# A change to a kernel

A Trainium2 kernel in Tile for eight cores. Each change is traced through the code before it is run; then its result is given, and at the end why.

## The inputs

From the reference program:

~~~python
kernel_name = 'mk_adj_resnorm_d2_adj_r2_b83687'
~~~

The reference program's inputs, by name, type and shape, before any split over the cores:

~~~text
x: bfloat16 [16, 512, 128]
adj: bfloat16 [16, 512, 512]
L0_gnn_w_se: bfloat16 [3, 128]
L0_gnn_b_se: bfloat16 [3]
L0_gnn_conv1_w: bfloat16 [128, 128, 1]
L0_gnn_bn1_g: bfloat16 [128]
L0_gnn_bn1_b: bfloat16 [128]
L0_gnn_bn1_m: bfloat16 [128]
L0_gnn_bn1_v: bfloat16 [128]
L0_gnn_conv2_w: bfloat16 [128, 128, 17]
L0_gnn_bn2_g: bfloat16 [128]
L0_gnn_bn2_b: bfloat16 [128]
L0_gnn_bn2_m: bfloat16 [128]
L0_gnn_bn2_v: bfloat16 [128]
L0_gnn_w_msg: bfloat16 [128, 128]
L0_gnn_b_msg: bfloat16 [128]
L0_gnn_w_ih: bfloat16 [384, 256]
L0_gnn_b_ih: bfloat16 [384]
L0_gnn_w_hh: bfloat16 [384, 128]
L0_gnn_b_hh: bfloat16 [384]
L1_gnn_W: bfloat16 [128, 128]
L1_gnn_bW: bfloat16 [128]
L1_gnn_wai: bfloat16 [1, 128]
L1_gnn_bai: bfloat16 [1]
L1_gnn_waj: bfloat16 [1, 128]
L1_gnn_baj: bfloat16 [1]
~~~

## The kernel

This version passes the check below.

~~~python
import concourse.tile as tile
from concourse import bass, mybir
from concourse.libnrt import ArmIdentity, fabric_of
AF = mybir.ActivationFunctionType
OP = mybir.AluOpType
ET = mybir.EngineType
BF = mybir.dt.bfloat16
F32 = mybir.dt.float32
F32R = mybir.dt.float32r
ALL = ("core_a", "core_b", "hbm")
NB, N, D, TAPS, PAD = 2, 512, 128, 17, 8
MASK_NEG, SINK_NEG = -9000000000000000.0, -1000000000.0
def input_shard_spec():
    return {"x": (ALL, None, None), "adj": (ALL, None, None)}
class Bank:
    def __init__(self, shape, dt, name):
        self.shape, self.dt, self.name = shape, dt, name
        self.users, self.ap, self.spare = 0, None, 0
class Step:
    def __init__(self, ways, reads, writes, bias, lag):
        self.tilt, self.hold, self.pick = 0, 0, -1
        self.ways, self.reads, self.writes, self.bias, self.lag = ways, reads, writes, bias, lag
        self.eng, self.cost, self.fn = ways[0]
        self.deps, self.succ = {}, []
        self.banks = [k for k in reads if isinstance(k, Bank)]
class Plan:
    LAT = {("PE", "PE"): 0, ("V", "V"): 127, ("A", "A"): 142, ("G", "G"): 98, ("G", "V"): 80, ("V", "G"): 190, ("V", "A"): 128,
           ("A", "V"): 152, ("A", "G"): 70, ("V", "PE"): 150}
    def __init__(self):
        self.steps, self.seen_w, self.seen_r, self.bias = [], {}, {}, 0
    def add(self, ways, reads=(), writes=(), lag=0):
        s = Step(ways, list(reads), list(writes), self.bias, lag)
        for k in s.reads:
            for w in self.seen_w.get(k, ()):
                s.deps[w] = True
        for k in s.writes:
            for r in self.seen_r.get(k, ()):
                s.deps[r] = True
            if isinstance(k, Bank):
                for w in self.seen_w.get(k, ()):
                    s.deps[w] = True
        for k in s.reads:
            self.seen_r.setdefault(k, []).append(s)
        for k in s.writes:
            if isinstance(k, Bank):
                self.seen_w[k] = [s]
                self.seen_r[k] = []
            else:
                self.seen_w.setdefault(k, []).append(s)
        for k in set(s.reads + s.writes):
            if isinstance(k, Bank):
                k.users += 1
        s.deps.pop(s, None)
        self.steps.append(s)
        return s
    def lat(self, a, b):
        return a.lag + self.LAT.get((a, b), 200 if a == "PE" else 170 if b == "PE" else 140)
    def order(self, arrivals, engine_free):
        steps = self.steps
        for s in steps:
            s.succ = []
        for s in steps:
            for d in s.deps:
                d.succ.append(s)
        for s in reversed(steps):
            s.rank = s.cost + max([s.lag + self.LAT.get((s.eng, t.eng), 150) + t.rank for t in s.succ], default=0)
        for s in steps:
            s.prio = s.rank + s.bias + s.tilt
            s.at = {}
            s.base = max([arrivals[k] for k in s.reads if k in arrivals], default=0)
            s.left = len(s.deps)
        left = {}
        for s in steps:
            for k in set(s.reads + s.writes):
                if isinstance(k, Bank):
                    left[k] = left.get(k, 0) + 1
        free_at, banks, where, ticks, reader = dict(engine_free), [0] * 8, {}, {}, {}
        todo = [s for s in steps if not s.left]
        out, end_all = [], 0
        while todo:
            best = None
            for s in todo:
                need = [k for k in s.writes if isinstance(k, Bank) and k not in where]
                t0 = 0
                if need:
                    ok = [b for b in banks if b is not None]
                    if len(ok) <= max(k.spare for k in need):
                        continue
                    t0 = min(ok)
                way = None
                for w in s.ways if s.pick < 0 else s.ways[s.pick:s.pick + 1]:
                    t = max(t0, s.base, s.at.get(w[0], 0), free_at[w[0]])
                    for k in s.banks:
                        if k in reader and reader[k][0] != w[0]:
                            t = max(t, reader[k][1] + 140)
                    if way is None or t + w[1] < way[0] + way[1][1]:
                        way = (t, w)
                key = (way[0] + s.hold, -s.prio)
                if best is None or key < best[0]:
                    best = (key, s, need, way)
            assert best, "no bank can be freed"
            _, s, need, (t, w) = best
            got = []
            for k in need:
                i = min((b, i) for i, b in enumerate(banks) if b is not None)[1]
                banks[i] = None
                where[k] = i
                got.append((k, i))
            cost = w[1]
            if w[0] == "PE":
                tick = int((t + 1906) // 3413)
                cost *= 1.0 if ticks.get(tick - 1, 0) > 1570 else 1.62
                ticks[tick] = ticks.get(tick, 0) + w[1]
            end = t + cost
            free_at[w[0]] = end
            for k in s.banks:
                if k not in reader or reader[k][1] < end:
                    reader[k] = (w[0], end)
            end_all = max(end_all, end)
            out.append((s, w, t, got))
            todo.remove(s)
            for u in s.succ:
                for x in u.ways:
                    u.at[x[0]] = max(u.at.get(x[0], 0), end + s.lag + self.LAT.get((w[0], x[0]), 200 if w[0] == "PE" else 170 if x[0] == "PE" else 140))
                u.left -= 1
                if not u.left:
                    todo.append(u)
            for k in set(s.reads + s.writes):
                if isinstance(k, Bank):
                    left[k] -= 1
                    if not left[k]:
                        banks[where[k]] = end + 190
        assert len(out) == len(steps), "unplaced steps"
        return end_all, out
    def emit(self, order, alloc):
        for s, w, t, got in order:
            for k, i in got:
                k.ap = alloc(k, i)
            w[2]()
GH = "nmpT{}"
YH = "n{}"
GATE = (0, 1)
ONE_S = (1, 1)
ADD_X = (1, 1)
ADD_M = (1, 1)
FORM = "BA"
TILT = []
HOLD = []
PICK = []
GATHERS = [[(0, 4)], [(0, 2), (2, 4)]]
def kernel(tc, ins, outs):
    nc = tc.nc
    V, S, T, G = nc.vector, nc.scalar, nc.tensor, nc.gpsimd
    out = outs[0]
    PIECES = 3
    with tc.sbuf_pool(name="const", bufs=1) as cp, tc.psum_pool(name="banks", bufs=1) as pp:
        def const(shape, dt, name):
            return cp.tile(shape, dt, name=name)
        land = const([128, 8, NB, 512], BF, "land")
        with tc.collective(replica_groups=[list(range(8))], shared_outs=[land[:]], sems=PIECES) as cc, \
                tc.manual_schedule():
            body(tc, nc, V, S, T, G, ins, out, const, pp, land, cc)
def body(tc, nc, V, S, T, G, ins, out, const, pp, land, cc):
    idle = const([128, 512], BF, "idle")
    V.memset(idle[:], 0.0)
    ident = const([128, 128], BF, "ident")
    ones = const([128, 128], BF, "ones")
    V.memset(ones[:], 1.0)
    G.affine_select(out=ident[:], in_=ones[:], compare_op=OP.is_equal, fill=0.0, base=0,
                    pattern=[[-1, 128]], channel_multiplier=1)
    xN = const([128, NB, 4, D], BF, "xN")
    wse = const([3, D], BF, "wse")
    vB = const([4, D], BF, "vB")
    vD = const([4, D], BF, "vD")
    vC = const([9, D], BF, "vC")
    c1N = const([128, D], BF, "c1N")
    c2N = const([128, D * TAPS], BF, "c2N")
    adjN = const([128, NB, 4, N], BF, "adjN")
    wihN = const([128, 3, 2 * D], BF, "wihN")
    whhN = const([128, 3, D], BF, "whhN")
    wmN = const([128, D], BF, "wmN")
    WN = const([128, D], BF, "WN")
    bmrow = const([128, D], BF, "bmrow")
    bab = const([128, 2], BF, "bab")
    V.memset(bmrow[:], 0.0)
    V.memset(bab[:], 0.0)
    ld = nc.sync.dma_start
    bnv = ["bn1_v", "bn2_v", "bn1_g", "bn2_g", "bn1_m", "bn2_m", "bn1_b", "bn2_b"]
    xv = ins["x"].rearrange("b (p j) d -> p b j d", j=4)
    def row(q, t, i, name):
        q(out=t[i:i + 1, :], in_=ins["L0_gnn_" + name][None, :])
    ld(out=xN[:, 0], in_=xv[:, 0])
    ld(out=wse[:], in_=ins["L0_gnn_w_se"][:, :])
    ld(out=xN[:, 1], in_=xv[:, 1])
    for i in range(3):
        row(ld, vB, i, bnv[i])
    row(G.dma_start, vB, 3, bnv[3])
    ld(out=c1N[:], in_=ins["L0_gnn_conv1_w"].rearrange("o i k -> o (i k)"))
    ld(out=adjN[:, 0], in_=ins["adj"][0].rearrange("(p j) m -> p j m", j=4))
    ld(out=wmN[:], in_=ins["L0_gnn_w_msg"][:, :])
    ld(out=bmrow[0:1], in_=ins["L0_gnn_b_msg"][None, :])
    ld(out=c2N[:], in_=ins["L0_gnn_conv2_w"].rearrange("o i k -> o (i k)"))
    ld(out=wihN[:], in_=ins["L0_gnn_w_ih"].rearrange("(g p) i -> p g i", p=128))
    ld(out=whhN[:], in_=ins["L0_gnn_w_hh"].rearrange("(g p) i -> p g i", p=128))
    ld(out=adjN[:, 1], in_=ins["adj"][1].rearrange("(p j) m -> p j m", j=4))
    ld(out=WN[:], in_=ins["L1_gnn_W"][:, :])
    for i in range(4):
        row(G.dma_start, vD, i, bnv[4 + i])
    nhalf = const([128, 4], F32, "nhalf")
    V.memset(nhalf[:], -0.5)
    warm = const([128, 4], F32, "warm")
    S.activation(warm[:], nhalf[:], AF.Exp)
    root = const([128, 2], BF, "root")
    V.memset(root[0:64], 0.07177734375 / 64)
    V.memset(root[64:128], ((4e-5 * D) ** 0.5 - 0.07177734375) / 64)
    sinkc = const([128, 1], F32, "sinkc")
    V.memset(sinkc[:], SINK_NEG)
    Wrep = const([128, 96], BF, "Wrep")
    V.memset(Wrep[:], 0.0)
    hpad = const([128, NB, N + 2 * PAD], BF, "hpad")
    V.memset(hpad[:, :, 0:PAD], 0.0)
    V.memset(hpad[:, :, N + PAD:], 0.0)
    zS = [const([128, 4, 129], BF, f"zS{b}") for b in range(NB)]
    R = [const([96, 512], F32R, f"R{b}") for b in range(NB)]
    L = [const([96, 512], F32R, f"L{b}") for b in range(NB)]
    for b in range(NB):
        V.memset(zS[b][:, :, 128:129], 1.0)
        if not b:
            V.memset(R[b][32:64].bitcast(F32), -1.0)
            V.memset(L[b][0:32].bitcast(F32), -1.0)
    cen = const([128, 128], BF, "cen")
    cenm = const([128, 128], BF, "cenm")
    plan = Plan()
    def dcost(n, x=1.0):
        return 65 + n / 0.96 / x
    def acost(n, aps=0, sb=0):
        return (93 if sb else 51) + 0.833 * n + 93 * aps
    def dve(n, fn, r, w, x=1.0):
        plan.add([("V", dcost(n, x), fn)], r, w)
    def act(n, fn, r, w, aps=0, sb=0):
        plan.add([("A", acost(n, aps, sb), fn)], r, w)
    def pool(cost, fn, r, w, lag=0):
        plan.add([("G", cost, fn)], r, w, lag)
    def pe(n, fn, r, w):
        plan.add([("PE", 0.514 * n, fn)], r, w)
    def evac(n, dst, src, r, w, x=1.0):
        plan.add([("V", dcost(n, x), lambda: V.tensor_copy(dst, src())), ("A", acost(n), lambda: S.copy(dst, src()))], r, w)
    def mm(bank, sub, lhsT, rhs, start, stop, n, r):
        pe(n, lambda: T.matmul(sub(bank.ap), lhsT=lhsT, rhs=rhs, start=start, stop=stop, skip_group_check=True),
           r, [bank])
    def load_vc():
        for k, (dst, src) in enumerate(((vC[0:3, :], ins["L0_gnn_b_ih"].rearrange("(g p) -> g p", p=128)),
                                        (vC[3:6, :], ins["L0_gnn_b_hh"].rearrange("(g p) -> g p", p=128)),
                                        (vC[6:7, :], ins["L1_gnn_wai"][:, :]), (vC[7:8, :], ins["L1_gnn_waj"][:, :]),
                                        (vC[8:9, :], ins["L1_gnn_bW"][None, :]), (bab[0:1, 0:1], ins["L1_gnn_bai"][None, :]),
                                        (bab[0:1, 1:2], ins["L1_gnn_baj"][None, :]))):
            pool(500, lambda dst=dst, src=src: G.dma_start(out=dst, in_=src), [], ["vC" if k < 5 else "bab"], 2000)
    def stay_warm():
        for k in range(4):
            p = Bank([128, 512], F32, f"warm{k}")
            p.spare = 2
            mm(p, whole, idle[:, 0:128], idle[:], True, True, 512, ["warm"])
    def warm_up():
        p = Bank([128, 512], F32, "warmps")
        for k in range(4):
            mm(p, whole, idle[:, 0:128], idle[:], True, True, 512, [])
    whole = lambda ap: ap[:]
    xT = [const([128, 512], BF, f"xT{b}") for b in range(NB)]
    msg = [const([128, 4, 128], BF, f"msg{b}") for b in range(NB)]
    wmT = const([128, 128], BF, "wmT")
    def tposes(bank, srcs, r, n=128, k=128):
        def go():
            for i, s in enumerate(srcs):
                T.transpose(bank.ap[:, i] if len(srcs) > 1 else bank.ap[:], s, ident[0:k, 0:k])
        pe(n * len(srcs), go, r, [bank])
    def x_front(b):
        p = Bank([128, 4, 128], BF, f"xTp{b}")
        tposes(p, [xN[:, b, j] for j in range(4)], [f"x{b}"])
        evac(512, xT[b][:], lambda: p.ap[:].rearrange("p j q -> p (j q)"), [p], [f"xT{b}"], 2)
    def wse_prep():
        p = Bank([128, 3], BF, "wsep")
        tposes(p, [wse[:]], ["wse"], 3, 3)
        dve(9, lambda: V.tensor_copy(Wrep[:].rearrange("c (k w) -> c k w", w=32)[:, :, 0:3],
                                     p.ap[:].unsqueeze(1).broadcast_to([128, 3, 3])), [p], ["Wrep"])
    def sim(b):
        p2 = Bank([96, 512], F32, f"SS{b}")
        if ONE_S[b]:
            p = p2
        else:
            p = Bank([64, 512], F32, f"S{b}")
            mm(p, whole, Wrep[:, 0:64], xT[b][:], True, True, 512, ["Wrep", f"xT{b}"])
        mm(p2, whole, Wrep[:], xT[b][:], True, True, 512, ["Wrep", f"xT{b}"])
        h = 0.5 ** 0.5
        act(512, lambda: S.activation(R[b][0:32], p.ap[0:32], AF.Square, scale=h), [p], [f"RL{b}"])
        act(512, lambda: S.activation(L[b][32:64], p.ap[32:64], AF.Square, scale=h), [p], [f"RL{b}"])
        evac(512, R[b][64:96], lambda: p2.ap[64:96], [p2], [f"RL{b}"])
        evac(512, L[b][64:96], lambda: p2.ap[64:96], [p2], [f"RL{b}"])
    def wm_prep():
        p = Bank([128, 128], BF, "wmp")
        tposes(p, [wmN[:]], ["wm"])
        evac(128, wmT[:], lambda: p.ap[:], [p], ["wmT"], 2)
    bmb = const([128, 128], BF, "bmb")
    def bm_prep():
        p = Bank([128, 128], F32, "bmp")
        mm(p, whole, ones[:], bmrow[:], True, True, 128, ["bm"])
        evac(128, bmb[:], lambda: p.ap[:], [p], ["bmb"])
    def message(b):
        p = Bank([128, 4, 128], F32, f"msgp{b}")
        def go():
            if not ADD_M[b]:
                T.matmul(p.ap[:], lhsT=ones[:], rhs=bmrow[:].unsqueeze(1).broadcast_to([128, 4, 128]),
                         start=True, stop=False, skip_group_check=True)
            for j in range(4):
                T.matmul(p.ap[:, j], lhsT=xT[b][:, 128 * j:128 * j + 128], rhs=wmT[:], start=(ADD_M[b] and j == 0),
                         stop=(j == 3), skip_group_check=True)
        if ADD_M[b]:
            pe(512, go, ["wmT", f"xT{b}"], [p])
            pre = const([128, 4, 128], BF, f"pre{b}")
            dve(512, lambda: V.tensor_tensor(pre[:], p.ap[:], bmb[:].unsqueeze(1).broadcast_to([128, 4, 128]), OP.add),
                [p, "bmb"], [f"pre{b}"])
            plan.add([("V", dcost(512, 4), lambda: V.tensor_scalar(msg[b][:], pre[:], 0.0, None, OP.max)),
                      ("A", acost(512, 0, 1), lambda: S.activation(msg[b][:], pre[:], AF.Relu))], [f"pre{b}"], [f"msg{b}"])
        else:
            pe(1044, go, ["bm", "wmT", f"xT{b}"], [p])
            plan.add([("A", acost(512), lambda: S.activation(msg[b][:], p.ap[:], AF.Relu)),
                      ("V", dcost(512), lambda: V.tensor_scalar(msg[b][:], p.ap[:], 0.0, None, OP.max))], [p], [f"msg{b}"])
    nmpT = [const([128, 512], BF, f"nmpT{b}") for b in range(NB)]
    def nmp(b):
        pn = Bank([128, 512], F32, f"pn{b}")
        for h in range(2):
            pa = Bank([128, 2, 4, 128], BF, f"pa{b}{h}")
            pa.spare = 3
            for i in range(2):
                def go(i=i, pa=pa, h=h):
                    for j in range(4):
                        T.transpose(pa.ap[:, i, j], adjN[:, b, j].rearrange("p (q k) -> p k q", k=4)[:, 2 * h + i],
                                    ident[:])
                pe(512, go, [f"adj{b}"], [pa])
            for i in range(2):
                jm = 2 * h + i
                p = Bank([128, 512], F32, f"pe{b}{jm}")
                p.spare = 1
                e = const([128, 512], BF, f"E{b}{jm}")
                a = const([128, 512], BF, f"A{b}{jm}")
                mm(p, whole, L[b][:, 128 * jm:128 * jm + 128], R[b][:], True, True, 512, [f"RL{b}"])
                act(512, lambda e=e, p=p: S.activation(e[:], p.ap[:], AF.Exp, scale=2.0), [p], [f"E{b}{jm}"])
                dve(512, lambda e=e, a=a, pa=pa, i=i: V.tensor_tensor(
                    a[:], e[:], pa.ap[:, i].rearrange("q j p -> q (j p)"), OP.mult), [f"E{b}{jm}", pa], [f"A{b}{jm}"], 2)
                mm(pn, whole, msg[b][:, jm], a[:], jm == 0, jm == 3, 512, [f"msg{b}", f"A{b}{jm}"])
        evac(512, nmpT[b][:], lambda: pn.ap[:], [pn], [f"nmpT{b}"])
    w1T = const([128, 128], BF, "w1T")
    w2T = const([128, TAPS, 128], BF, "w2T")
    sc = const([128, 2], F32, "sc")
    bi = const([128, 2], F32, "bi")
    tb = const([128, 2], F32, "tb")
    rs = const([128, 2], F32, "rs")
    rs2 = const([128, 2], F32, "rs2")
    cols = const([128, 4], F32, "cols")
    cold = const([128, 4], F32, "cold")
    dg2 = const([128, 128], BF, "dg2")
    def conv_prep():
        p = Bank([128, 4], BF, "vBp")
        tposes(p, [vB[:]], ["vB"], 4, 4)
        dve(8, lambda: V.tensor_copy(cols[:, 0:4], p.ap[:]), [p], ["cols"])
        dve(8, lambda: V.tensor_scalar(rs[:], cols[:, 0:2], 1e-5, None, OP.add), ["cols"], ["rs"])
        pool(664, lambda: G.tensor_tensor(rs2[:], rs[:], nhalf[:, 0:2], OP.pow), ["rs"], ["rs2"])
        dve(8, lambda: V.tensor_tensor(sc[:], cols[:, 2:4], rs2[:], OP.mult), ["rs2", "cols"], ["sc"])
        dve(128, lambda: V.tensor_scalar(dg2[:], ident[:], sc[:, 1:2], None, OP.mult), ["sc"], ["dg2"])
        pd = Bank([128, 4], BF, "vDp")
        tposes(pd, [vD[:]], ["vD"], 4, 4)
        dve(8, lambda: V.tensor_copy(cold[:], pd.ap[:]), [pd], ["cold"])
        dve(8, lambda: V.tensor_tensor(tb[:], cold[:, 0:2], sc[:], OP.mult), ["sc", "cold"], ["tb"])
        dve(8, lambda: V.tensor_tensor(bi[:], cold[:, 2:4], tb[:], OP.subtract), ["tb", "cold"], ["bi"])
        p1 = Bank([128, 128], BF, "w1p")
        tposes(p1, [c1N[:]], ["c1"])
        evac(128, w1T[:], lambda: p1.ap[:], [p1], ["w1T"], 2)
        c2v = c2N[:].rearrange("o (i k) -> o k i", k=TAPS)
        for k0 in range(0, TAPS, 4):
            kn = min(4, TAPS - k0)
            pw = Bank([128, 4, 128], F32, f"w2p{k0}")
            def go(p=pw, k0=k0, kn=kn):
                for k in range(kn):
                    T.matmul(p.ap[:, k], lhsT=c2v[:, k0 + k], rhs=dg2[:], start=(k == 0), stop=True,
                             skip_group_check=True)
            pe(128 * kn, go, ["c2", "dg2"], [pw])
            evac(128 * kn, w2T[:, k0:k0 + kn], lambda p=pw, kn=kn: p.ap[:, 0:kn], [pw], [f"w2T{k0 // 4}"])
    xcT = [const([128, 512], BF, f"xcT{b}") for b in range(NB)]
    def conv(b):
        p = Bank([128, 512], F32, f"c1{b}")
        mm(p, whole, w1T[:], xT[b][:], True, True, 512, ["w1T", f"xT{b}"])
        act(512, lambda: S.activation(hpad[:, b, PAD:PAD + N].rearrange("c (p j) -> c j p", j=4),
                                      p.ap[:].rearrange("c (j p) -> c j p", j=4), AF.Relu,
                                      bias=bi[:, 0:1], scale=sc[:, 0:1]), [p, "bi", "sc"], [f"h{b}"], 2)
        q = Bank([128, 512], F32, f"c2{b}")
        for k in range(TAPS):
            mm(q, whole, w2T[:, k], hpad[:, b, k:k + N], k == 0, k == TAPS - 1, 512, [f"w2T{k // 4}", f"h{b}"])
            if k == 0 and not ADD_X[b]:
                mm(q, whole, ident[:], xT[b][:].rearrange("d (j p) -> d p j", j=4), False, False, 512, [f"xT{b}"])
        if ADD_X[b]:
            xs = const([128, 512], BF, f"xs{b}")
            dve(576, lambda: V.scalar_tensor_tensor(xs[:].rearrange("d (j p) -> d j p", j=4),
                                                    q.ap[:].rearrange("d (p j) -> d j p", j=4), bi[:, 1:2],
                                                    xT[b][:].rearrange("d (j p) -> d j p", j=4), OP.add, OP.add),
                [q, "bi", f"xT{b}"], [f"xs{b}"])
            plan.add([("V", dcost(512, 4), lambda: V.tensor_scalar(xcT[b][:], xs[:], 0.0, None, OP.max)),
                      ("A", acost(512, 0, 1), lambda: S.activation(xcT[b][:], xs[:], AF.Relu))], [f"xs{b}"], [f"xcT{b}"])
        else:
            plan.add([("A", acost(512, 1), lambda: S.activation(
                          xcT[b][:].rearrange("d (j p) -> d p j", j=4), q.ap[:].rearrange("d (p j) -> d p j", j=4),
                          AF.Relu, bias=bi[:, 1:2])),
                      ("V", dcost(576), lambda: V.tensor_scalar(
                          xcT[b][:].rearrange("d (j p) -> d j p", j=4), q.ap[:].rearrange("d (p j) -> d j p", j=4),
                          bi[:, 1:2], 0.0, OP.add, OP.max))], [q, "bi"], [f"xcT{b}"])
    wihT = const([128, 2, 3, 128], BF, "wihT")
    whhT = const([128, 3, 128], BF, "whhT")
    WT = const([128, 128], BF, "WT")
    vi = const([128, 1], BF, "vi")
    vj = const([128, 128], BF, "vj")
    vi8 = const([128, 1], BF, "vi8")
    vj8 = const([128, 128], BF, "vj8")
    vj2 = const([128, 128], BF, "vj2")
    C8 = const([128, 1], F32, "C8")
    bWb = const([128, 128], BF, "bWb")
    bWrep = const([128, 128], BF, "bWrep")
    Cc = const([128, 1], F32, "Cc")
    cab = const([128, 2], F32, "cab")
    brz0 = const([128, 2], F32, "brz0")
    brz = const([128, 2], F32, "brz")
    bn = const([128, 2], F32, "bn")
    cb = const([128, 9], BF, "cb")
    def gate_prep():
        for h in range(2):
            p = Bank([128, 3, 128], BF, f"wih{h}")
            tposes(p, [wihN[:, g, 128 * h:128 * h + 128] for g in range(3)], ["wih"])
            evac(384, wihT[:, h], lambda p=p: p.ap[:], [p], [f"wihT{h}"], 2)
        dve(128, lambda: V.tensor_scalar(whhN[:, 2], whhN[:, 2], 0.5, None, OP.mult), ["whh"], ["whhh"], 4)
        p2 = Bank([128, 3, 128], BF, "whhp")
        tposes(p2, [whhN[:, g] for g in range(3)], ["whh", "whhh"])
        evac(384, whhT[:], lambda: p2.ap[:], [p2], ["whhT"], 2)
        p3 = Bank([128, 9], BF, "vCp")
        tposes(p3, [vC[:]], ["vC"], 9, 9)
        dve(9, lambda: V.tensor_copy(cb[:], p3.ap[:]), [p3], ["cb"])
        dve(2, lambda: V.tensor_tensor(brz0[:], cb[:, 0:2], cb[:, 3:5], OP.add), ["cb"], ["brz0"])
        dve(2, lambda: V.tensor_scalar(brz[:], brz0[:], 0.5, None, OP.mult), ["brz0"], ["brz"])
        dve(2, lambda: V.tensor_scalar(bn[:, 1:2], cb[:, 5:6], 0.5, None, OP.mult), ["cb"], ["bn1"])
        dve(2, lambda: V.tensor_tensor(bn[:, 0:1], cb[:, 2:3], bn[:, 1:2], OP.add), ["cb", "bn1"], ["bn0"])
    def attn_prep():
        p = Bank([128, 128], F32, "WTp")
        mm(p, whole, WN[:], cen[:], True, True, 128, ["W", "cen"])
        evac(128, WT[:], lambda: p.ap[:], [p], ["WT"])
        p2 = Bank([128, 2], F32, "vvp")
        mm(p2, whole, WN[:], cb[:, 6:8], True, True, 10, ["W", "cb"])
        if "B" in FORM:
            dve(1, lambda: V.tensor_copy(vi[:], p2.ap[:, 0:1]), [p2], ["vi"])
            dve(128, lambda: V.tensor_copy(vj[:], p2.ap[:, 1:2].broadcast_to([128, 128])), [p2], ["vj"])
        if "A" in FORM:
            dve(1, lambda: V.tensor_scalar(vi8[:], p2.ap[:, 0:1], 0.8, None, OP.mult), [p2], ["vi8"])
            dve(128, lambda: V.tensor_scalar(vj8[:], p2.ap[:, 1:2].broadcast_to([128, 128]), 0.8, None, OP.mult), [p2], ["vj8"])
            dve(128, lambda: V.tensor_scalar(vj2[:], p2.ap[:, 1:2].broadcast_to([128, 128]), 0.2, None, OP.mult), [p2], ["vj2"])
        dve(128, lambda: V.tensor_copy(bWrep[:], cb[:, 8:9].broadcast_to([128, 128])), ["cb"], ["bWrep"])
        p3 = Bank([128, 136], F32, "bWp")
        def go():
            T.matmul(p3.ap[:, 0:128], lhsT=bWrep[:], rhs=cen[:], start=True, stop=True, skip_group_check=True)
            T.matmul(p3.ap[:, 128:130], lhsT=bWrep[:], rhs=cb[:, 6:8], start=False, stop=False, skip_group_check=True)
            T.matmul(p3.ap[:, 128:130], lhsT=ones[:], rhs=bab[:], start=False, stop=True, skip_group_check=True)
        pe(150, go, ["bWrep", "cb", "bab", "cen"], [p3])
        evac(128, bWb[:], lambda: p3.ap[:, 0:128], [p3], ["bWb"])
        dve(2, lambda: V.tensor_copy(cab[:], p3.ap[:, 128:130]), [p3], ["cab"])
        dve(1, lambda: V.tensor_tensor(Cc[:], cab[:, 0:1], cab[:, 1:2], OP.add), ["cab"], ["Cc"])
        if "A" in FORM:
            dve(1, lambda: V.tensor_scalar(C8[:], Cc[:], 0.8, None, OP.mult), ["Cc"], ["C8"])
    x1T = [const([128, 512], BF, f"x1T{b}") for b in range(NB)]
    x1 = [const([128, 4, 128], BF, f"x1{b}") for b in range(NB)]
    SQ = float(D) ** 0.5
    def gru(b):
        t = {}
        for name, g in (("r", 0), ("z", 1)):
            p = Bank([128, 512], F32, f"{name}{b}")
            p.spare = 1
            t[name] = const([128, 512], BF, f"t{name}{b}")
            mm(p, whole, wihT[:, 1, g], nmpT[b][:], True, False, 512, ["wihT1", f"nmpT{b}"])
            mm(p, whole, whhT[:, g], xT[b][:], False, False, 512, ["whhT", f"xT{b}"])
            mm(p, whole, wihT[:, 0, g], xcT[b][:], False, True, 512, ["wihT0", f"xcT{b}"])
            act(512, lambda p=p, t=t, name=name, g=g: S.activation(t[name][:], p.ap[:], AF.Tanh, scale=0.5,
                                                                    bias=brz[:, g:g + 1]),
                [p, "brz"], [f"t{name}{b}"], 1)
        pg = Bank([128, 512], F32, f"ghn{b}")
        pg.spare = 1
        mm(pg, whole, whhT[:, 2], xT[b][:], True, True, 512, ["whhT", f"xT{b}", GH.format(b)])
        q, zm, w, n, e = [const([128, 512], BF, f"{nm}{b}") for nm in ("q", "zm", "w", "n", "e")]
        dve(576, lambda: V.scalar_tensor_tensor(q[:], pg.ap[:], bn[:, 1:2], t["r"][:], OP.add, OP.mult),
            [f"tr{b}", pg, "bn1"], [f"q{b}"])
        wide = GATE[b]
        if not wide:
            dve(512, lambda: V.tensor_scalar(zm[:], t["z"][:], -1.0, None, OP.add), [f"tz{b}"], [f"zm{b}"], 4)
            dve(512, lambda: V.scalar_tensor_tensor(w[:], t["z"][:], 3.0, xT[b][:], OP.add, OP.mult),
                [f"tz{b}", f"xT{b}"], [f"wx{b}"])
            terms = [(w, f"wx{b}", cen), (e, f"e{b}", cenm)]
        else:
            x3 = const([128, 512], BF, f"x3{b}")
            plan.add([("V", dcost(512, 4), lambda: V.tensor_scalar(x3[:], xT[b][:], 3.0, None, OP.mult)),
                      ("G", 1452, lambda: G.tensor_scalar(x3[:], xT[b][:], 3.0, None, OP.mult))], [f"xT{b}"], [f"x3{b}"])
            plan.add([("V", dcost(512, 2), lambda: V.tensor_tensor(w[:], t["z"][:], xT[b][:], OP.mult)),
                      ("G", 1107, lambda: G.tensor_tensor(w[:], t["z"][:], xT[b][:], OP.mult))],
                     [f"tz{b}", f"xT{b}"], [f"wx{b}"])
            zm, terms = t["z"], [(x3, f"x3{b}", cen), (w, f"wx{b}", cen), (n, f"n{b}", cen), (e, f"e{b}", cenm)]
        pi = Bank([128, 512], F32, f"gin{b}")
        pi.spare = 1
        mm(pi, whole, wihT[:, 1, 2], nmpT[b][:], True, False, 512, ["wihT1", f"nmpT{b}", GH.format(b)])
        mm(pi, whole, whhT[:, 2], xT[b][:], False, False, 512, ["whhT", f"xT{b}"])
        mm(pi, whole, wihT[:, 0, 2], xcT[b][:], False, False, 512, ["wihT0", f"xcT{b}"])
        mm(pi, whole, ident[:], q[:], False, True, 512, [f"q{b}"])
        act(512, lambda: S.activation(n[:], pi.ap[:], AF.Tanh, bias=bn[:, 0:1]), [pi, "bn0"], [f"n{b}"], 1)
        dve(512, lambda: V.tensor_tensor(e[:], zm[:], n[:], OP.mult), [f"tz{b}" if wide else f"zm{b}", f"n{b}"], [f"e{b}"], 2)
        for h in range(2):
            K = f"{b}{h}"
            py = Bank([128, 2, 129], F32, f"y{K}")
            for k, (src, key, wt) in enumerate(terms):
                def go(src=src, wt=wt, k=k, py=py, h=h):
                    for i in range(2):
                        c0 = 256 * h + 128 * i
                        T.matmul(py.ap[:, i, 0:128], lhsT=src[:, c0:c0 + 128], rhs=wt[:], start=(i == 0 and k == 0),
                                 stop=(k == len(terms) - 1), skip_group_check=True)
                    if not k:
                        T.matmul(py.ap[:, :, 128], lhsT=ones[:], rhs=root[:], start=False, stop=True,
                                 skip_group_check=True)
                pe(256 if k else 300, go, [key, "cen", "cenm", YH.format(b)] if k < len(terms) - 1 else [key], [py])
            ss, r = [const([128, 2], F32, f"{nm}{K}") for nm in ("ss", "rb")]
            for i in range(2):
                junk = const([128, 129], BF, f"junk{K}{i}")
                act(129, lambda i=i, junk=junk, ss=ss, py=py: S.activation(junk[:], py.ap[:, i], AF.Square, scale=1 / SQ,
                                                                          accum_out=ss[:, i:i + 1]), [py], [f"ss{K}"], 1)
            pool(664, lambda r=r, ss=ss: G.tensor_tensor(r[:], ss[:], nhalf[:, 0:2], OP.pow), [f"ss{K}"], [f"rb{K}"])
            dve(256, lambda h=h, r=r, py=py: V.tensor_tensor(
                x1[b][:, 2 * h:2 * h + 2], py.ap[:, :, 0:128], r[:].unsqueeze(2).broadcast_to([128, 2, 128]), OP.mult),
                [py, f"rb{K}"], [f"x1{K}"])
            pt = Bank([128, 2, 128], BF, f"x1Tp{K}")
            tposes(pt, [x1[b][:, 2 * h + i] for i in range(2)], [f"x1{K}"])
            evac(256, x1T[b][:, 256 * h:256 * h + 256], lambda pt=pt: pt.ap[:].rearrange("p a b -> p (a b)"), [pt],
                 [f"x1T{b}"], 2)
    negm = [const([128, 4, N], BF, f"negm{b}") for b in range(NB)]
    yo = [land[:, 0, b].rearrange("p (j d) -> p j d", j=4) for b in range(NB)]
    def mask(b):
        for j in range(4):
            plan.add([("G", 1880, lambda j=j: G.tensor_scalar(negm[b][:, j], adjN[:, b, j], 0.0, MASK_NEG, OP.is_le, OP.mult)),
                      ("V", dcost(512, 4), lambda j=j: V.tensor_scalar(negm[b][:, j], adjN[:, b, j], 0.0, MASK_NEG,
                                                                       OP.is_le, OP.mult))], [f"adj{b}"], [f"ng{b}{j}"])
    def attn(b):
        form = FORM[b]
        vjx, vix, cx, kj, ki, kc = (vj, vi, Cc, "vj", "vi", "Cc") if form == "B" else (vj8, vi8, C8, "vj8", "vi8", "C8")
        xnat = x1T[b][:].rearrange("d (j p) -> d p j", j=4)
        ajb = Bank([128, 512], F32, f"ajb{b}")
        mm(ajb, whole, vjx[:], xnat, True, True, 512, [kj, f"x1T{b}"])
        ajS = const([128, 512], BF, f"ajS{b}")
        if form == "A":
            evac(512, ajS[:], lambda: ajb.ap[:], [ajb], [f"ajS{b}"])
        pai = Bank([128, 4], F32, f"ai{b}")
        def go():
            for j in range(4):
                T.matmul(pai.ap[:, j:j + 1], lhsT=x1T[b][:, 128 * j:128 * j + 128], rhs=vix[:], start=(j == 0),
                         stop=(j == 3), skip_group_check=True)
        pe(120, go, [ki, f"x1T{b}"], [pai])
        ai = const([128, 4], F32, f"aiS{b}")
        dve(66, lambda: V.tensor_scalar(ai[:], pai.ap[:], cx[:], None, OP.add), [pai, kc], [f"ai{b}"])
        pz = Bank([128, 4, 128], F32, f"zz{b}")
        def goz():
            for j in range(4):
                T.matmul(pz.ap[:, j], lhsT=x1T[b][:, 128 * j:128 * j + 128], rhs=WT[:], start=(j == 0),
                         stop=(j == 3), skip_group_check=True)
        pe(512, goz, ["WT", f"x1T{b}"], [pz])
        dve(512, lambda: V.tensor_tensor(zS[b][:, :, 0:128], pz.ap[:], bWb[:].unsqueeze(1).broadcast_to([128, 4, 128]),
                                         OP.add), [pz, "bWb"], [f"zS{b}"])
        for h in range(2):
            K = f"{b}{h}"
            mx, u, m0, M, b1, b2, sk, den, ss, rb = [
                const([128, 2], F32, f"{nm}{K}") for nm in
                ("mx", "u", "m0", "M", "b1", "b2", "sk", "den", "ssb", "rrb")]
            ws = [const([128, 512], F32, f"w{K}{i}") for i in range(2)]
            prs = [const([128, 512], BF, f"pr{K}{i}") for i in range(2)]
            a2 = ai[:, 2 * h:2 * h + 2]
            if form == "B":
                for i in range(2):
                    dve(530, lambda i=i, ws=ws, mx=mx, h=h: V.tensor_tensor_reduce(
                        ws[i][:], ajb.ap[:], negm[b][:, 2 * h + i], scale=1.0, scalar=-3e38, op0=OP.add, op1=OP.max,
                        accum_out=mx[:, i:i + 1]), [ajb, f"ng{b}{2 * h + i}"], [f"mx{K}", f"w{K}{i}"])
                dve(8, lambda u=u, mx=mx, a2=a2: V.tensor_tensor(u[:], mx[:], a2, OP.add), [f"mx{K}", f"ai{b}"], [f"u{K}"])
                dve(8, lambda u=u, m0=m0: V.scalar_tensor_tensor(m0[:], u[:], 0.2, u[:], OP.mult, OP.max), [f"u{K}"], [f"m0{K}"])
                dve(8, lambda M=M, m0=m0: V.tensor_scalar(M[:], m0[:], SINK_NEG, None, OP.max), [f"m0{K}"], [f"M{K}"])
                dve(8, lambda b1=b1, a2=a2, M=M: V.tensor_tensor(b1[:], a2, M[:], OP.subtract), [f"M{K}", f"ai{b}"], [f"b1{K}"])
                dve(8, lambda b2=b2, a2=a2, M=M: V.scalar_tensor_tensor(b2[:], a2, 0.2, M[:], OP.mult, OP.subtract),
                    [f"M{K}", f"ai{b}"], [f"b2{K}"])
                act(2, lambda sk=sk, M=M: S.activation(sk[:], M[:], AF.Exp, bias=sinkc[:], scale=-1.0), [f"M{K}"], [f"sk{K}"])
                for i in range(2):
                    p1, p2 = [const([128, 512], BF, f"{nm}{K}{i}") for nm in ("p1", "p2")]
                    act(512, lambda p1=p1, w=ws[i], b1=b1, i=i: S.activation(p1[:], w[:], AF.Exp, bias=b1[:, i:i + 1]),
                        [f"w{K}{i}", f"b1{K}"], [f"p1{K}{i}"])
                    act(512, lambda p2=p2, w=ws[i], b2=b2, i=i: S.activation(p2[:], w[:], AF.Exp, bias=b2[:, i:i + 1], scale=0.2),
                        [f"w{K}{i}", f"b2{K}"], [f"p2{K}{i}"])
                    plan.add([("V", dcost(512, 2), lambda p1=p1, p2=p2, pr=prs[i]: V.tensor_tensor(pr[:], p1[:], p2[:], OP.max)),
                              ("G", 1107, lambda p1=p1, p2=p2, pr=prs[i]: G.tensor_tensor(pr[:], p1[:], p2[:], OP.max))],
                             [f"p1{K}{i}", f"p2{K}{i}"], [f"pr{K}{i}"])
            else:
                for i in range(2):
                    j = 2 * h + i
                    rl = const([128, 512], BF, f"rl{K}{i}")
                    plan.add([("V", dcost(512, 4) + 63, lambda rl=rl, j=j: V.tensor_scalar(rl[:], ajS[:], ai[:, j:j + 1], 0.0, OP.add, OP.max)),
                              ("A", acost(512, 1, 1), lambda rl=rl, j=j: S.activation(rl[:], ajS[:], AF.Relu, bias=ai[:, j:j + 1])),
                              ("G", 1961, lambda rl=rl, j=j: G.tensor_scalar(rl[:], ajS[:], ai[:, j:j + 1], 0.0, OP.add, OP.max))],
                             [f"ajS{b}", f"ai{b}"], [f"rl{K}{i}"])
                    pm = Bank([128, 512], F32, f"pm{K}{i}")
                    pm.spare = 1
                    mm(pm, whole, ident[:], negm[b][:, j], True, False, 512, [f"ng{b}{j}", f"x1T{b}"])
                    mm(pm, whole, vj2[:], xnat, False, True, 512, ["vj2", f"x1T{b}"])
                    dve(524, lambda i=i, ws=ws, mx=mx, rl=rl, pm=pm: V.tensor_tensor_reduce(
                        ws[i][:], rl[:], pm.ap[:], scale=-1.0, scalar=-SINK_NEG, op0=OP.add, op1=OP.min,
                        accum_out=mx[:, i:i + 1]), [f"rl{K}{i}", pm], [f"mx{K}{i}", f"w{K}{i}"])
                    act(512, lambda i=i, ws=ws, mx=mx, pr=prs[i]: S.activation(pr[:], ws[i][:], AF.Exp, scale=-1.0,
                                                                               bias=mx[:, i:i + 1]),
                        [f"w{K}{i}", f"mx{K}{i}"], [f"pr{K}{i}"], 1, 1)
                act(2, lambda sk=sk, mx=mx: S.activation(sk[:], mx[:], AF.Exp, bias=sinkc[:]), [f"mx{K}0", f"mx{K}1"], [f"sk{K}"], 1, 1)
            po = Bank([128, 2, 129], F32, f"po{K}")
            pt = Bank([128, 2, 4, 128], BF, f"pt{K}")
            y = const([128, 2, 129], F32, f"y2{K}")
            for i in range(2):
                def gop(pr=prs[i], pt=pt, i=i):
                    for jm in range(4):
                        T.transpose(pt.ap[:, i, jm], pr[:].rearrange("p (q k) -> p k q", k=4)[:, jm], ident[:])
                pe(512, gop, [f"pr{K}{i}"], [pt])
                pT = const([128, 4, 128], BF, f"pT{K}{i}")
                evac(512, pT[:], lambda pt=pt, i=i: pt.ap[:, i], [pt], [f"pT{K}{i}"], 2)
                def gov(pT=pT, po=po, i=i):
                    for jm in range(4):
                        T.matmul(po.ap[:, i], lhsT=pT[:, jm], rhs=zS[b][:, jm], start=(i == 0 and jm == 0),
                                 stop=(jm == 3), skip_group_check=True)
                pe(516, gov, [f"pT{K}{i}", f"zS{b}"], [po])
            dve(8, lambda den=den, po=po, sk=sk: V.tensor_tensor(den[:], po.ap[:, :, 128], sk[:], OP.add),
                [po, f"sk{K}"], [f"den{K}"])
            dve(8, lambda den=den, y=y: V.tensor_scalar(y[:, :, 128], den[:], (1e-5 * D) ** 0.5, None, OP.mult),
                [f"den{K}"], [f"dd{K}"])
            for i in range(2):
                j = 2 * h + i
                dve(190, lambda y=y, i=i, j=j, po=po, den=den: V.scalar_tensor_tensor(
                    y[:, i, 0:128], x1[b][:, j], den[:, i:i + 1], po.ap[:, i, 0:128], OP.mult, OP.add),
                    [po, f"den{K}", f"x1{K}"], [f"y2{K}{i}"])
                junk = const([128, 129], F32, f"junkb{K}{i}")
                plan.add([("A", acost(129, 1, 1), lambda y=y, i=i, ss=ss, junk=junk: S.activation(
                               junk[:], y[:, i], AF.Square, scale=1 / SQ, accum_out=ss[:, i:i + 1])),
                          ("V", dcost(137), lambda y=y, i=i, ss=ss, junk=junk: V.tensor_tensor_reduce(
                               junk[:], y[:, i], y[:, i], scale=1.0 / D, scalar=0.0, op0=OP.mult, op1=OP.add,
                               accum_out=ss[:, i:i + 1]))], [f"y2{K}{i}", f"dd{K}"], [f"ss2{K}"])
            pool(664, lambda ss=ss, rb=rb: G.tensor_tensor(rb[:], ss[:], nhalf[:, 0:2], OP.pow), [f"ss2{K}"], [f"rrb{K}"])
            plan.add([(e, c, lambda y=y, rb=rb, h=h, o=o: o.tensor_tensor(
                yo[b][:, 2 * h:2 * h + 2], y[:, :, 0:128], rb[:].unsqueeze(2).broadcast_to([128, 2, 128]), OP.mult))
                for e, c, o in (("V", 337, V), ("G", 640, G))], [f"rrb{K}", f"y2{K}0", f"y2{K}1"], [f"yo{K}"])
        for n, (lo, hi) in enumerate(GATHERS[b]):
            pool(400, lambda n=n, lo=lo, hi=hi: gather(b, lo, hi, n + sum(len(g) for g in GATHERS[:b])),
                 [f"yo{b}{h}" for h in range(2) if lo <= 2 * h < hi], [f"sent{b}{n}"], 1700)
            plan.add([("Q", 1000 + 640 * (hi - lo), lambda: None)], [f"sent{b}{n}"], [f"stored{b}{n}"])
    def gather(b, lo, hi, piece):
        src = yo[b][:, lo:hi].rearrange("p j d -> p (j d)")
        lnd = land[:, :, b, D * lo:D * hi]
        dst = out.rearrange("(r b) (p j) d -> b p r (j d)", b=NB, j=4)[b][:, :, D * lo:D * hi]
        fab = fabric_of("TRN2")
        everyone = [ArmIdentity(k, n=128) for k in range(128)]
        by_logical = {a.logical: a for a in everyone}
        sem = cc.sems[piece]
        for arm in tc.SwitchCoreId(engines=[ET.Pool, ET.SP], n=128):
            rank = arm.logical % 8
            base = arm.logical - rank
            r0 = by_logical[base].pa
            mask = lambda a: fab.get_dma_mask(a.pa.rid, int(a.pa.se_id), r0.rid, int(r0.se_id))
            if rank:
                cc.remote_dma(lnd[:, rank], src, remote_sem=sem, pid=r0.pnc,
                              routing_id=r0.rid, dma_engine_mask=mask(arm))
            else:
                inc = sum(bin(mask(by_logical[base + r])).count("1") for r in range(1, 8))
                cc.wait_entry_barrier(synchronizes=[])
                cc.wait_inc(sem, inc, acquire=[lnd[:, 1:]])
                nc.sync.dma_start(out=dst, in_=lnd)
    warm_up()
    plan.bias = -20000
    dve(460, lambda: V.memset(R[1][32:64].bitcast(F32), -1.0), [], ["RL1"])
    dve(460, lambda: V.memset(L[1][0:32].bitcast(F32), -1.0), [], ["RL1"])
    dve(38, lambda: V.tensor_scalar(cen[:], ident[:], -1.0 / 128, None, OP.add), [], ["cen"])
    dve(38, lambda: V.tensor_scalar(cenm[:], cen[:], -1.0, None, OP.mult), ["cen"], ["cenm"])
    plan.bias = 30000
    for b in range(NB):
        x_front(b)
    wse_prep()
    wm_prep()
    if any(ADD_M):
        bm_prep()
    conv_prep()
    load_vc()
    gate_prep()
    attn_prep()
    for b in range(NB):
        plan.bias = 30000 * (1 - b)
        sim(b)
        message(b)
        nmp(b)
        conv(b)
        gru(b)
        plan.bias = 0 * (1 - b)
        mask(b)
        attn(b)
    plan.bias = -90000
    stay_warm()
    arrivals = dict(x0=2400, x1=3100, c1=4400, c2=8000, wse=2400, vB=3850, vD=6150, adj0=6150, wm=6300, bm=6300, wih=8600, whh=9150, adj1=10700, W=10900, warm=2400, vC=8500)
    engine_free = dict(V=2050, A=1500, G=4150, PE=550, Q=0)
    for s, t, h, k in zip(plan.steps, TILT, HOLD, PICK):
        s.tilt, s.hold, s.pick = t, h, k
    plan.arrv, plan.efv = arrivals, engine_free
    best = plan.order(arrivals, engine_free)
    plan.emit(best[1], lambda k, i: pp.tile(k.shape, k.dt, name=k.name, tag=f"bank{i}"))
    return best
~~~

## The check

Each version is built for the chip and then run in the instruction-level simulator with its race detector on. The run must end, and the outputs must be finite and agree with the reference within bounds. A version can fail by a data race, a semaphore race, a deadlock, NaN or inf, wrong values, a read of memory that it has not written, or a refusal by the build. The simulator fills memory that was never written with NaN and refuses most reads of bytes that still belong to an earlier tile. Tile gives a tile its slot at its first write; tiles of one tag take their slots in the order in which the code first writes them, while other ready work may be reordered; a deadlock over slots is found when the kernel is built. The race detector takes semaphore waits and drains, with what follows from them, as order. Queue order serves between TensorE's matmuls and transposes, except in the row-tile case below; on another engine it does not order a compute instruction's write after an earlier compute instruction's read, whatever the distance. It also counts as data races, when nothing orders them, two engines on one PSUM bank and 32-partition quadrant, reads included; two matmuls from different row tiles of one tiling mode into one bank and quadrant; and two Pool instructions in which different Q7 cores both read or both write the same 16 partitions, the cores being counted from each operand's start partition. A wait on an engine's compute instruction covers its earlier compute instructions. Most reads of SBUF or PSUM bytes last written under another tensor's name are refused, padding included.

## Change 1, to the kernel above

~~~diff
--- before.py
+++ after.py
@@ -144,9 +144,9 @@
 ADD_X = (1, 1)
 ADD_M = (1, 1)
 FORM = "BA"
-TILT = []
-HOLD = []
-PICK = []
+TILT = [473673, 40236, 41971, 93519, -445065, 2152, -37397, -343316, 247814, -99954, 215255, 24602, 663908, 230404, -48721, 772868, 454747, -5073, 631438, -116543, 429991, 332066, -289985, 290665, -266561, 106555, 105236, 1061710, 548444, 579652, -21348, -5705, 143060, 329445, 261501, 6073, 154080, 308391, 354516, -150099, -312859, 481172, -578506, 315035, -214274, 135256, 262947, 227097, -287979, 166384, 48738, 24846, -696516, -106593, 377982, 568659, -33577, -38570, 234129, -72671, -40499, -149119, 602344, -167917, 495277, 112385, -303265, 371947, 54996, 296751, -456517, 342215, -238356, 502778, 442014, -235345, 304907, 292663, -167099, 137938, -167339, 422302, 325094, 353132, -321523, 174885, -242807, -584998, -415122, 519564, -221690, 156202, -443376, 57101, 171247, 432593, -71104, 498885, -180883, 48310, 271766, 178199, 443715, 242479, 137698, 301890, 524592, -12453, 311934, 618987, 512831, 165964, 8125, 85929, 276564, -455436, 330851, 329713, 28925, -166125, 231586, 62911, 163477, 153028, -221111, 569378, -7562, 73400, 414532, 308177, -202232, -244669, -308266, -184308, 532223, 292725, -404688, -49978, 329634, 155023, -91941, 313350, 539524, -24195, 35213, -27944, 78799, 12515, 321169, -157751, -442879, -116898, 225878, 560635, -60399, 1903, 189861, 64351, 83253, 2375, 494132, 252963, 321491, -417287, 306521, 688549, 23890, 302920, 58517, -34847, 493588, -19052, 356866, -414583, 309885, 613955, 268623, 37745, 104763, 246367, -66832, -112305, -21093, 386509, 274392, 120851, -31107, -82674, 225200, 151625, 336813, 874220, 374025, -93002, 251476, 465201, -29543, 356477, -196437, 387364, -424972, 450874, -236984, -71008, -159194, 177393, -12976, -118455, 426322, 127769, 404822, 89478, 522762, 323488, -323416, 277326, 195899, -128809, 428759, 114486, -192609, -27615, -46884, 68190, 295732, -109460, 335332, 213298, 689003, 166401, 80212, 110696, 20873, 166408, -90042, 36214, -85199, 216477, 134990, -305117, -130183, 173125, 719048, 1167280, 510017, 527649, 257787, 287981, 65169, 284835, 121900, 38745, -339951, -67667, 165380, -74858, 138010, 395803, 464133, -26719, 180741, 423190, 89098, 196284, 12945, -335926, 377040, -87127, 348463, -110036, -31850, 315270, 50837, 456032, 245403, -133270, 52228, -67268, 308485, 61903, 361181, -310703, 382626, 175113, 76493, -141374, -157207, 585038, 242385, 168584, -107549, 390451, 654726, -221388, -426644, 461505, -463855, 125586, -117556, -441589, 225320, 479659, 102740, -134376, 92779, 225500, -20056, 7907, 291722, -215820, -39068, 99182, -189532, 180282, 82800, 5998, -292695, -6506, 69917, -57542, 255679, 97335, 149646, 833637, 100400, 272096, -256050, 301789, 146250, 115297, -101137, -220422, -191698, 126598, 294785, 201186, 211351, 567430, 193244, -109846, 261985, 64898, -146682, 357630, 433989, 340810, 194178, -454125, 311307, 613695, -158824, -455821, -91777, 257401, -260784, 308204, 363672, -393937, 212244, 192786, -245294, -262467, 205263, 128060, 22262, 282305, 102661, 156702, 9049, 240850, 200192, -568100, -433139, -434361, 391325, 273336, 435773, 458294, -164772, -155722, -97413]
+HOLD = [-136, 173, -208, 0, -263, 0, 0, 0, 20, -111, 0, 0, 0, -286, -67, 51, 0, -100, 0, 118, 360, 0, -48, 457, -320, -148, -348, 0, 339, 557, -244, -143, -162, 166, -55, 116, -130, 0, 0, 0, 0, 0, 129, 0, -58, 0, -149, 0, 0, 0, 0, 394, -41, -345, -82, 141, -378, -337, 0, 0, 0, 0, 0, 0, 0, 293, -278, 0, 581, 0, 126, 0, 494, 0, 0, -257, 0, 437, 513, 0, 249, 475, -225, 0, 0, 0, 0, -173, 0, 0, -63, 0, 184, 0, -154, -298, 0, 0, 0, 0, -341, -273, -199, 0, 0, -148, 0, -48, 48, -352, 0, 0, 0, 82, 0, 0, 92, 0, 0, -78, 0, -334, -184, -266, -191, -294, -344, 276, 0, 0, 46, 155, 0, -127, 0, 0, 0, 107, -68, -313, 0, 0, 365, 382, -59, 191, -56, -71, -34, 408, 511, 272, 0, -218, 564, 0, -48, 189, 0, 0, 0, 289, 0, 0, -182, 565, 560, -35, -316, -327, -307, -140, 0, 0, -77, -334, 0, 513, 20, 0, 321, 0, 389, 0, 0, 0, 0, -21, -119, 0, 0, 0, 0, 0, 382, 385, 134, 0, 0, 0, -275, 0, 409, 0, 0, -190, 0, -8, 249, 242, -72, 157, -35, 327, 313, -214, 76, -95, 0, -276, 0, 0, 0, -123, 597, 2, 0, 171, 0, 0, 593, 234, 0, 325, 349, 191, 0, 0, 458, 0, 0, 249, 378, 319, 429, 343, 0, 177, 0, 98, 362, 591, -189, 0, -32, 403, 107, -148, -162, 593, 0, 224, 68, 82, 273, 0, 0, 0, 176, 375, 0, -244, 440, 0, 0, 0, 14, 0, 0, 442, -303, 262, 0, 0, 101, 311, 0, 139, 205, 472, 17, 0, 0, 463, 116, 0, 0, -14, 326, -76, 137, 0, -150, 0, 404, 124, 0, 0, -324, 0, 389, -121, 224, 0, 494, 489, 421, -221, 238, -217, 0, -64, 0, 0, 239, 0, 0, 156, -360, 481, 334, 0, 0, 13, 549, 96, 578, 0, -231, -269, 0, 0, 0, 383, -226, 0, 348, -69, 0, -5, 349, 0, 0, 0, 514, 0, 198, 0, 0, 0, 49, 0, 0, 172, -166, 0, 207, 101, 0, 0, -195, 573, 0, 373, 0, -118, 381, 234, 408, 64, 463]
+PICK = [-1, -1, -1, -1, -1, -1, -1, -1, -1, 1, -1, 0, -1, -1, -1, 0, -1, 1, -1, -1, -1, -1, -1, -1, -1, -1, -1, -1, -1, 0, -1, 0, -1, 1, -1, 1, -1, 0, -1, 1, -1, -1, -1, -1, -1, -1, -1, -1, 0, -1, 0, -1, -1, 0, -1, -1, -1, -1, -1, -1, -1, 1, -1, -1, -1, -1, -1, -1, -1, -1, -1, -1, -1, -1, -1, -1, -1, 0, -1, -1, -1, -1, -1, -1, -1, -1, -1, -1, -1, -1, -1, -1, -1, -1, -1, -1, -1, -1, -1, -1, -1, -1, -1, -1, -1, -1, -1, -1, -1, -1, -1, -1, -1, -1, -1, -1, -1, -1, -1, -1, -1, -1, -1, -1, -1, -1, -1, -1, -1, -1, -1, -1, -1, -1, -1, -1, -1, -1, -1, -1, -1, -1, -1, -1, -1, -1, -1, -1, -1, 1, -1, -1, -1, -1, -1, -1, -1, -1, 1, 0, -1, 0, -1, -1, -1, -1, -1, -1, -1, -1, -1, -1, -1, -1, -1, -1, -1, -1, -1, -1, 0, -1, -1, -1, -1, -1, -1, -1, -1, -1, 1, -1, 1, -1, 1, -1, -1, -1, -1, -1, -1, -1, -1, -1, -1, 0, -1, -1, 1, -1, -1, -1, -1, 1, -1, -1, -1, -1, 0, -1, 1, -1, 1, -1, -1, -1, -1, -1, -1, 1, -1, -1, -1, -1, -1, -1, -1, -1, -1, -1, -1, -1, -1, -1, -1, -1, -1, -1, -1, -1, -1, -1, -1, 1, -1, -1, -1, -1, -1, -1, -1, -1, -1, -1, -1, -1, -1, -1, -1, -1, -1, -1, -1, -1, 0, -1, -1, -1, -1, -1, -1, -1, -1, -1, -1, 0, -1, -1, -1, -1, -1, -1, -1, -1, -1, -1, -1, -1, -1, -1, -1, -1, -1, -1, -1, -1, -1, -1, -1, -1, -1, -1, -1, 0, 0, -1, 0, -1, -1, -1, -1, -1, -1, 0, -1, -1, -1, -1, 1, -1, -1, -1, -1, -1, -1, 0, -1, -1, -1, -1, -1, -1, -1, -1, -1, 1, -1, 0, 2, -1, -1, -1, -1, 1, -1, -1, -1, -1, -1, -1, -1, -1, -1, 0, -1, -1, -1, -1, 0, -1, -1, -1, 0, -1, -1, -1, -1, -1, -1, -1, -1]
 GATHERS = [[(0, 4)], [(0, 2), (2, 4)]]
 def kernel(tc, ins, outs):
     nc = tc.nc
~~~

### Trace

1. The diff in order. `TILT = [...]` replaces an empty list and feeds `s.tilt`. `HOLD = [...]` feeds `s.hold`. `PICK = [...]` feeds `s.pick`. No shape, tile, semaphore, index or operand is edited. What can move is the emission order, the engine of two- and three-way steps, and the `bank{i}` tag given to each PSUM tile.

2. Do the lists line up with the steps? `zip(plan.steps, TILT, HOLD, PICK)` goes by position. Steps 0-3 are the `warm_up` matmuls, 4-5 the `RL1` memsets, 6 `cen`, 7 `cenm`, 8 the x0 transposes and 9 their `evac`; `PICK[9]` is 1, so `S.copy`. Step 11 is 0 (V), 15 is 0 (`wmT`), 17 is 1 (`bmb`), 29 is 0 (`w1T`). Steps 31, 33, 35, 37, 39 hold 0, 1, 1, 0, 1, which are the five `w2T` evacuations. After seven `load_vc` steps (40-46), 48, 50 and 53 hold 0 for `wihT` and `whhT`, and 61 holds 1 for `WT`. Step 77 is the first evacuation of `sim(0)`, pick 0. Every entry checked lands on a step with several ways.

3. Can a pick run past the ways? `s.ways[s.pick:s.pick + 1]` would be empty, and `way` would stay None. The values are -1, 0, 1 and a single 2 near the end, in the region of `attn(1)`. There `FORM[1]` is "A", and `rl` has V, A and G. Not every late index is counted here, but the early alignment is exact and the 2 stands in the right region. A list short at the tail would leave defaults.

4. Is every engine alternative legal? The G ways are `x3`, `w`, `pr`, `rl`, `negm` and the final `yo` multiply. Their operands (`xT`, `t["z"]`, `p1`, `p2`, `ajS`, `ai`, `adjN`, `y`, `rb`) are SBUF tiles, so GpSimd's bar from PSUM, as the Trainium skill's PSUM page states it, is kept. PSUM evacuations offer only V and A. The `ss` alternatives agree: `scale=1 / SQ` before Square equals `scale=1.0 / D` on y·y.

5. Can tilt or hold break a dependency? A step enters `todo` only when `u.left` reaches zero, and hold or tilt appear only in `key = (way[0] + s.hold, -s.prio)`. The order therefore stays topological, even with a hold of -378. What remains is a dependency missing from the keys.
   - `cenm` reads `cen`; the product terms carry "cen" and "cenm", and the last term follows through the bank.
   - `whhN[:, 2]` is scaled before its transpose through "whhh".
   - `R[1]` and `L[1]` memsets write "RL1", which the distance matmul reads.
   - `y[:, :, 128]` is "dd", and the Square reads it beside `y2`.
   - `x1T` halves share one key, and every reader waits on both.
   - `ident`, `ones`, `root`, `hpad` borders and the zeros of `bab` are written before any plan step is emitted.
   No uncovered pair appears.

6. Can accumulation groups be shuffled? Every `mm` writes a Bank, and `add` makes each writer depend on the previous one: the `start` matmul comes first and `stop` last. `p3` opens with `start=True` on 0:128 and then writes 128:130 without it; those bits are clear, so they are overwritten and then added to. It is one step, unaffected.

7. Could the slots deadlock? A bank returns to `banks` only when `left[k]` is zero, that is, after its last user is placed. `emit` calls `pp.tile(... tag=f"bank{i}")` just before the first writer in that same order. Each tag's next tile is thus first written after all users of the previous one have been issued, and no wait runs backwards.

8. Could `assert best` fire? A new order could open eight banks with no closer ready. The `spare` limits (1 on gates, `pe` and `pm`, 3 on `pa`, 2 on warm fillers) restrain openings, and the main key is still time. A complete placement cannot be computed by hand; per-step lists fitted this exactly suggest an order that this same function completed. This is the residual risk.

9. PSUM conflicts between engines: Tile tracks same-bank pairs and adds the waits, so a new V or A choice gets its own semaphore. `reader` is only a time estimate.

10. Do the gathers cross? Each uses its own `cc.sems[piece]`, with pieces 0, 1, 2 fixed by arguments rather than order. `yo` keys precede each send, and senders do not wait on rank 0's later work. This closes for any order.

11. Forecast: no fault is found. The riskiest new thing is bank reuse under the changed order, closed by `if not left[k]: banks[where[k]] = end + 190` together with allocation at emission. The version should pass, with an exhausted-bank assertion as the small remaining danger.

Verdict before the run: it passes the check (chance of passing: 92 in 100).

### Result

The version was refused by the build.

~~~text
AssertionError: tensor_tensor on nc.gpsimd: max with in0 dt.bfloat16, in1 dt.bfloat16 and out dt.bfloat16 has no Pool-engine datapath: with a floating-point out the Pool engine runs only pow, or add, subtract and mult on floating-point inputs (neuron-cc: NCC_IBIR766 "the Pool engine only supports pow/add/subtract/mult for float TensorTensor", or NCC_IXCG966 / NCC_IXCG083 when in0 is a 32- or 64-bit integer); use nc.vector.tensor_tensor
~~~

## Trying a fix

The message refuses a Pool `tensor_tensor` with `max` on bfloat16 inputs and output. The only such call is the "G", 1107 way of the `pr` step in the form "B" branch, which `FORM[0]` selects for `attn(0)`. Counting `plan.add` calls puts its four `pr` steps at 177, 180, 205 and 208. `PICK[208]` is 1, so `s.ways[1:2]` leaves only G there; `PICK[177]` is -1 and may choose G by time. The new `PICK` line, with the order from `TILT` and `HOLD`, set this off. This repair removes the illegal way for all four steps, and maps pick 1 on the remaining single way to 0, since an empty slice would leave `way` as None. The other Pool `tensor_tensor` calls use pow or mult. Bounding the pick keeps all three lists intact.

~~~diff
--- before.py
+++ after.py
@@ -597,6 +597,5 @@
                     act(512, lambda p2=p2, w=ws[i], b2=b2, i=i: S.activation(p2[:], w[:], AF.Exp, bias=b2[:, i:i + 1], scale=0.2),
                         [f"w{K}{i}", f"b2{K}"], [f"p2{K}{i}"])
-                    plan.add([("V", dcost(512, 2), lambda p1=p1, p2=p2, pr=prs[i]: V.tensor_tensor(pr[:], p1[:], p2[:], OP.max)),
-                              ("G", 1107, lambda p1=p1, p2=p2, pr=prs[i]: G.tensor_tensor(pr[:], p1[:], p2[:], OP.max))],
+                    plan.add([("V", dcost(512, 2), lambda p1=p1, p2=p2, pr=prs[i]: V.tensor_tensor(pr[:], p1[:], p2[:], OP.max))],
                              [f"p1{K}{i}", f"p2{K}{i}"], [f"pr{K}{i}"])
             else:
@@ -710,5 +709,5 @@
     engine_free = dict(V=2050, A=1500, G=4150, PE=550, Q=0)
     for s, t, h, k in zip(plan.steps, TILT, HOLD, PICK):
-        s.tilt, s.hold, s.pick = t, h, k
+        s.tilt, s.hold, s.pick = t, h, min(k, len(s.ways) - 1)
     plan.arrv, plan.efv = arrivals, engine_free
     best = plan.order(arrivals, engine_free)
~~~

No floating-point Pool max between two tensors remains, and every pick now yields at least one way; -1 and all legal picks keep their values. Moving the maxima to V shifts later placements, so `assert best` could find no free bank. A second refusal could also hide in the Pool `tensor_scalar` ways, such as `rl` under pick 2. Dependencies and bank release still follow the same code, so passing remains likely. Chance of passing: 85 in 100.

The patched version passed the check.

The pass confirms that the illegal way was the whole refusal; which engine step 177 took in the failing order stays unshown, and the patched version was not run on a chip. The patch cures the fault and gives up Pool for `pr`. The forecast's "Moving the maxima to V" is too wide: steps 180 and 205 hold pick 0, V already. Setting `PICK[208]` to 0 alone would leave step 177 free to choose G.

## Why change 1 failed

With a floating-point out, a Pool `tensor_tensor` runs only pow, add, subtract and mult; the build's message gives that rule. `order` chooses one way and `emit` calls only that one, through `w[2]()`. The kernel before the change holds the same lambda. Since it built, its order must have put every `pr` step on V, so the lambda never ran.

On a chip. The build refuses this version, so no program exists and nothing reaches a chip.

The trace in hindsight. Step 4 went wrong. It asked "Is every engine alternative legal?", listed `pr` with `p1` and `p2` among the G ways, and closed on SBUF placement. Memory was checked; operation and dtype were not. The printed line shows `OP.max` on `BF` tiles, alone among the Pool `tensor_tensor` ways: the others use `OP.mult`, and the fixed Pool `tensor_tensor` steps use `OP.pow`. That contrast marked the one to test.

The trace also never asked which alternatives the passing build had actually emitted. The earlier pass vouched for no unchosen lambda.

Step 3 settled the 2 in `PICK` by region and left the late indices uncounted. Carrying the count of step 2 on would have shown that `PICK[208]` forces a `pr` step onto G. Steps 8 and 11 then put the remaining risk on exhausted banks, which is not what the build reported; the patched version was placed and passed. The positions recounted in step 2 hold.

To carry over. When a change only reorders steps or picks among engine alternatives, check each alternative it can newly emit for operation and dtype on that engine, as well as memory; a Pool `tensor_tensor` with a floating-point out takes only pow, add, subtract and mult.
